# Reordering of the layer-0 attention pipeline around the shared PSUM bank for turned scores and turned weights

A Trainium2 kernel in raw Bass, reviewed for correctness before it was run.

## The reference

~~~python
import numpy as np
import jax
import jax.numpy as jnp
def _softmax(x, axis=-1):
    return jax.nn.softmax(x, axis=axis)
def _gelu(x):
    return jax.nn.gelu(x, approximate=True)
def _silu(x):
    return jax.nn.silu(x)
def _sigmoid(x):
    return jax.nn.sigmoid(x)
def _layernorm(x, axis=-1, eps=1e-05):
    m = jnp.mean(x, axis=axis, keepdims=True)
    v = jnp.var(x, axis=axis, keepdims=True)
    return (x - m) / jnp.sqrt(v + eps)
def _scatter_add(tgt, idx, src, axis=0):
    return tgt.at[idx].add(src)
def _segment_sum(src, seg, n):
    return jax.ops.segment_sum(src, seg, n)
kernel_name = 'mk_gnn_preln_d2_gnn_r32_10fe89'
def setup_inputs(seed: int=0):
    np.random.seed(seed)
    _w = jnp.asarray
    def _rec_inputs():
        import jax
        import jax.numpy as jnp
        _gk = jax.random.key(seed)
        x = -0.000202 + 1 * jax.random.normal(jax.random.fold_in(_gk, 1), (50000, 128), jnp.float32)
        src = jax.random.randint(jax.random.fold_in(_gk, 2), (50000,), 0, 50000, jnp.int32)
        dst = jax.random.randint(jax.random.fold_in(_gk, 3), (50000,), 0, 50000, jnp.int32)
        _o = jnp.argsort(dst, stable=True)
        src = src[_o]
        dst = dst[_o]
        edge_attr_64 = 0.000135552 + 1.00015 * jax.random.normal(jax.random.fold_in(_gk, 12), (50000, 64), jnp.float32)
        return (x, src, dst, edge_attr_64)
    x, src, dst, edge_attr_64 = _rec_inputs()
    def _L0_gnn_setup():
        import jax, jax.numpy as jnp
        import numpy as np
        import math
        N, D_IN, H, C = (50000, 128, 4, 32)
        E = 25000
        key = jax.random.key(seed)
        ks = jax.random.split(key, 12)
        s = 0.05
        inp = {'x': jax.random.normal(ks[0], (N, D_IN), dtype=jnp.float32), 'edge_index': jax.random.randint(ks[1], (2, E), 0, N, dtype=jnp.int32), 'Wq': jax.random.normal(ks[2], (D_IN, H * C), dtype=jnp.float32) * s, 'bq': jax.random.normal(ks[3], (H * C,), dtype=jnp.float32) * s, 'Wk': jax.random.normal(ks[4], (D_IN, H * C), dtype=jnp.float32) * s, 'bk': jax.random.normal(ks[5], (H * C,), dtype=jnp.float32) * s, 'Wv': jax.random.normal(ks[6], (D_IN, H * C), dtype=jnp.float32) * s, 'bv': jax.random.normal(ks[7], (H * C,), dtype=jnp.float32) * s, 'Wskip': jax.random.normal(ks[8], (D_IN, H * C), dtype=jnp.float32) * s, 'bskip': jax.random.normal(ks[9], (H * C,), dtype=jnp.float32) * s}
        return inp
    _L0_gnn_all = _L0_gnn_setup()
    _L0_gnn_in = {k: v for k, v in _L0_gnn_all.items() if k in ('Wq', 'bq', 'Wk', 'bk', 'Wv', 'bv', 'Wskip', 'bskip')}
    del _L0_gnn_all
    def _L1_gnn_setup():
        import jax, jax.numpy as jnp
        import numpy as np
        N_NODES = 50000
        N_EDGES = 25000
        D_FEAT = 128
        D_EDGE = 64
        EMBED = 128
        key = jax.random.key(seed)
        ks = jax.random.split(key, 6)
        node_features = jax.random.normal(ks[0], (N_NODES, D_FEAT), dtype=jnp.float32)
        senders = jax.random.randint(ks[1], (N_EDGES,), 0, N_NODES)
        receivers = jax.random.randint(ks[2], (N_EDGES,), 0, N_NODES)
        edge_features = jax.random.normal(ks[3], (N_EDGES, D_EDGE), dtype=jnp.float32)
        W_kernel = jax.random.normal(ks[4], (D_FEAT, 2 * EMBED), dtype=jnp.float32) * (2.0 / (D_FEAT + 2 * EMBED)) ** 0.5
        W_bias = jnp.zeros((2 * EMBED,), dtype=jnp.float32)
        We_kernel = jax.random.normal(ks[5], (D_EDGE, EMBED), dtype=jnp.float32) * (2.0 / (D_EDGE + EMBED)) ** 0.5
        We_bias = jnp.zeros((EMBED,), dtype=jnp.float32)
        return dict(node_features=node_features, senders=senders, receivers=receivers, edge_features=edge_features, W_kernel=W_kernel, W_bias=W_bias, We_kernel=We_kernel, We_bias=We_bias)
    _L1_gnn_all = _L1_gnn_setup()
    _L1_gnn_in = {k: v for k, v in _L1_gnn_all.items() if k in ('W_kernel', 'W_bias', 'We_kernel', 'We_bias')}
    del _L1_gnn_all
    return {'x': x, 'src': src, 'dst': dst, 'edge_attr_64': edge_attr_64, 'L0_gnn_Wq': _L0_gnn_in['Wq'], 'L0_gnn_bq': _L0_gnn_in['bq'], 'L0_gnn_Wk': _L0_gnn_in['Wk'], 'L0_gnn_bk': _L0_gnn_in['bk'], 'L0_gnn_Wv': _L0_gnn_in['Wv'], 'L0_gnn_bv': _L0_gnn_in['bv'], 'L0_gnn_Wskip': _L0_gnn_in['Wskip'], 'L0_gnn_bskip': _L0_gnn_in['bskip'], 'L1_gnn_W_kernel': _L1_gnn_in['W_kernel'], 'L1_gnn_W_bias': _L1_gnn_in['W_bias'], 'L1_gnn_We_kernel': _L1_gnn_in['We_kernel'], 'L1_gnn_We_bias': _L1_gnn_in['We_bias']}
def reference(x, src, dst, edge_attr_64, L0_gnn_Wq, L0_gnn_bq, L0_gnn_Wk, L0_gnn_bk, L0_gnn_Wv, L0_gnn_bv, L0_gnn_Wskip, L0_gnn_bskip, L1_gnn_W_kernel, L1_gnn_W_bias, L1_gnn_We_kernel, L1_gnn_We_bias):
    import jax
    import jax.numpy as jnp
    def _L0_gnn_ref(x, edge_index, Wq, bq, Wk, bk, Wv, bv, Wskip, bskip):
        import jax, jax.numpy as jnp
        import numpy as np
        import math
        N, D_IN, H, C = (50000, 128, 4, 32)
        E = 25000
        n = x.shape[0]
        q = (x @ Wq + bq).reshape(n, H, C)
        k = (x @ Wk + bk).reshape(n, H, C)
        v = (x @ Wv + bv).reshape(n, H, C)
        src, dst = (edge_index[0], edge_index[1])
        alpha = jnp.einsum('ehc,ehc->eh', q[dst], k[src]) / math.sqrt(C)
        amax = jax.ops.segment_max(alpha, dst, num_segments=n)
        ea = jnp.exp(alpha - amax[dst])
        denom = jax.ops.segment_sum(ea, dst, num_segments=n)
        alpha = ea / (denom[dst] + 1e-16)
        out = jax.ops.segment_sum(v[src] * alpha[:, :, None], dst, num_segments=n)
        out = out.reshape(n, H * C)
        out = out + (x @ Wskip + bskip)
        return out
    def _L1_gnn_ref(node_features, senders, receivers, edge_features, W_kernel, W_bias, We_kernel, We_bias):
        import jax, jax.numpy as jnp
        import numpy as np
        N_NODES = 50000
        N_EDGES = 25000
        D_FEAT = 128
        D_EDGE = 64
        EMBED = 128
        num_nodes = node_features.shape[-2]
        hW = node_features @ W_kernel + W_bias
        h_self, h = jnp.split(hW, 2, axis=-1)
        send_edges = h[senders]
        send_edges = send_edges + (edge_features @ We_kernel + We_bias)
        in_degree = jax.ops.segment_sum(jnp.ones_like(receivers), receivers, num_nodes).astype(jnp.float32)
        recv_degree = in_degree[receivers]
        send_edges = send_edges * jnp.clip(recv_degree, 1, None)[..., None]
        nodes = h_self + jax.ops.segment_sum(send_edges, receivers, num_nodes)
        return nodes
    edge_index = jnp.stack([src, dst])
    h = jnp.maximum(_layernorm(x, axis=-1), 0.0)
    x = x + _L0_gnn_ref(h, edge_index, L0_gnn_Wq, L0_gnn_bq, L0_gnn_Wk, L0_gnn_bk, L0_gnn_Wv, L0_gnn_bv, L0_gnn_Wskip, L0_gnn_bskip)
    h = jnp.maximum(_layernorm(x, axis=-1), 0.0)
    x = x + _L1_gnn_ref(h, src, dst, edge_attr_64, L1_gnn_W_kernel, L1_gnn_W_bias, L1_gnn_We_kernel, L1_gnn_We_bias)
    return x
_drawn_inputs = setup_inputs
def setup_inputs(seed=0):
    import zlib
    import numpy as np
    out = dict(_drawn_inputs(seed))
    spreads = {'L1_gnn_W_bias': (0.0, 0.1), 'L1_gnn_We_bias': (0.0, 0.1)}
    factors = {'L0_gnn_Wq': 8.0, 'L0_gnn_bq': 29.984, 'L0_gnn_Wk': 8.0, 'L0_gnn_bk': 64.0}
    for name, (base, spread) in spreads.items():
        noise = np.random.default_rng([zlib.crc32(name.encode()), seed]).standard_normal(out[name].shape)
        drawn = base * np.exp(spread * noise) if base else spread * noise
        out[name] = jnp.asarray(drawn.astype(out[name].dtype))
    for name, factor in factors.items():
        out[name] = (out[name] * factor).astype(out[name].dtype)
    return out
~~~

## The kernel before

This version passed the check below.

Parts that the change does not touch are left out, as marked.

~~~python
from contextlib import ExitStack
import numpy as np
import concourse.bass as bass
from concourse import mybir
from concourse.alu_op_type import AluOpType as ALU
F32 = mybir.dt.float32
BF16 = mybir.dt.bfloat16
I32 = mybir.dt.int32
ACT = mybir.ActivationFunctionType
AX_X = mybir.AxisListType.X
N, D, E, HEADS, DE = 50000, 128, 50000, 4, 64
CH = D // HEADS
NODES = 100
TILES = N // NODES
WIN = 128
B = 10
BATCHES = TILES // B
BH = B * HEADS
GROUP = B * NODES
STAT_SPANS = ((0, 12), (12, 25), (25, 37), (37, BATCHES))
HALF_UP = 12582912.0
EPS = 1e-5
BIG = 3.0e38
SCALE = 1.0 / float(np.sqrt(CH))
ROWS = 125
EROWS = E // ROWS
TG = TILES // ROWS
XW = D + 2
PB = 40
X_SLOTS = 6
KV_SLOTS = 3
PAIRS = PB // 2
LATE = 12
SEG = 2 * (WIN + 1)
EW = DE + 1
RSQRT_BITS = float(0x5F3759DF)
NEWTON = 3
STAT_STEPS = 4 + 3 * NEWTON + 1
NEVER = 2.0 * TILES
PARTS = (slice(0, 112), slice(112, ROWS))
LAST_PARTS = (slice(0, 96), slice(96, NODES))
FOURS = ((0, 4), (4, 8), (8, 10))
HALVES = ((0, 5), (5, 10))
N_ITEM = 8
ITEM = {"h0": 1, "h1": 2, "q0": 3, "q1": 4, "m0": 5, "q2": 6, "m1": 7, "m2": 8}
N_SOFT = 8
T_DVE = (STAT_STEPS + 8 + 1 + STAT_STEPS, 5)
T_ACT = (3, 2)
T_PE = (2, 2)
C_DVE = (STAT_STEPS + 16, 3)
C_ACT = (4, 2)
C_PE = (5, 2)
# ... lines 53 to 82 left out
def build(nc, x, edges, ea, Wq, bq, Wk, bk, Wv, bv, Ws, bs, W1, b1, We, be, out):
    x1 = nc.dram_tensor("x1_rows", (N, XW), F32, kind="Internal").ap()
    kv_rows = nc.dram_tensor("kv_rows", (N, 2 * D), F32, kind="Internal").ap()
    stat_rows = nc.dram_tensor("stat_rows", (N, 2), F32, kind="Internal").ap()
    seg_rows = nc.dram_tensor("seg_rows", (TILES, SEG), F32, kind="Internal").ap()
    edge_rows = nc.dram_tensor("edge_rows", (E, 2), I32, kind="Internal").ap()
    starts_dram = nc.dram_tensor("window_starts", (2 * TG, ROWS), I32, kind="Internal").ap()
    with ExitStack() as ctx:
        def sb(name, shape, dt=F32):
            return ctx.enter_context(nc.sbuf_tensor("sb_" + name, shape, dt))
        def bank(name):
            return ctx.enter_context(nc.psum_tensor("ps_" + name, [128, 512], F32))
        def sem(name):
            return ctx.enter_context(nc.semaphore(name))
        ident = sb("ident", [128, 128])
        iota = sb("iota", [128, NODES])
        ones = sb("ones", [128, 128])
# ... lines 100 to 116 left out
        mem_raw = sb("member", [128, 4 * B * NODES])
        vw_raw = sb("vw", [128, B * D])
        prod_raw = sb("prod", [128, B * D])
        hn_raw = sb("hn", [128, B * D])
# ... lines 121 to 126 left out
        member = mem_raw[:].rearrange("e (s t n) -> e s t n", s=4, t=B)
        vw = vw_raw[:].rearrange("e (t c) -> e t c", t=B)
        prod = prod_raw[:].rearrange("e (t c) -> e t c", t=B)
        hn = hn_raw[0:NODES, :].rearrange("n (t c) -> n t c", t=B)
        alpha = sb("alpha", [128, BH])
        segk = sb("segk", [BH, 2, SEG])
        fmax = sb("fmax", [BH, WIN])
        smax = sb("smax", [BH, WIN])
        dl = sb("dl", [BH, WIN])
        er = sb("er", [BH, WIN])
        fsum = sb("fsum", [BH, WIN])
        tot = sb("tot", [BH, WIN])
        tot_e = sb("tot_e", [BH, WIN])
        rtot = sb("rtot", [BH, WIN])
        wr = sb("wr", [BH, WIN])
        st = sb("st", [128, 2, 2 * B, 6])
        ssum = sb("ssum", [128, 2 * B])
# ... lines 144 to 165 left out
        hn1 = hn
        hs1 = vw
        haT = hT_raw[:, 0:3 * 8 * NODES].rearrange("c (g h t n) -> c g h t n", g=3, h=2, t=4)
        aeT = mT_raw[0:EW + 1, 0:2 * B * NODES].rearrange("c (s t n) -> c s t n", s=2, t=B)
# ... lines 170 to 300 left out
        class Attend:
            def __init__(self):
# ... lines 303 to 314 left out
                self.aT = s("alpha_turned")
                self.soft = s("softmax_step")
                self.exp = s("exp_done")
                self.wT = s("weights_turned")
                self.vw = s("values_weighed")
                self.agg = s("agg_ready")
                self.xo = s("x1_done")
# ... lines 322 to 362 left out
        P, A, R = Table(), Attend(), Message()
# ... lines 364 to 398 left out
        def _(sp):
# ... lines 400 to 500 left out
            def segments(k):
                wait(sp, A.soft, N_SOFT * (k - 1))
                if k == 0:
                    sp.wait_ge(seg_out, 16)
                rows = seg_rows[B * k:B * (k + 1), :].unsqueeze(1).to_broadcast([B, HEADS, SEG])
                sp.dma_start(segk[:, k % 2, :], rows).then_inc(A.seg[k % 2], 16)
            def store(m):
# ... lines 508 to 556 left out
            def features(k, found):
                if k == 0:
                    sp.wait_ge(A.vw, BATCHES)
                wait(sp, R.ae, 2 * (k - 3))
                for t, start in enumerate(found):
# ... lines 562 to 592 left out
        def _(pool):
            pool.memset(ones[:], 1.0).then_inc(const_made, 1)
            pool.memset(ident[:], 0.0).then_inc(const_made, 1)
            pool.iota(iota[:], pattern=[[1, NODES]], base=0, channel_multiplier=0,
                      allow_small_or_imprecise_dtypes=True).then_inc(const_made, 1)
# ... lines 598 to 605 left out
            pool.wait_ge(const_made, 7)
            pool.affine_select(out=ident[:], in_=ident[:], compare_op=ALU.not_equal, fill=1.0, base=0,
                               pattern=[[-1, 128]], channel_multiplier=1).then_inc(const_made, 1)
            def search_rows():
# ... lines 610 to 623 left out
            def gathers(k):
                wait(pool, A.vw, k - 3)
                for t in range(B):
                    if t == 5:
# ... lines 628 to 660 left out
        def _(dve):
# ... lines 662 to 711 left out
            def table_rows(b, j):
# ... lines 713 to 720 left out
                dve.tensor_tensor(kvp(b)[:, 2 * j:2 * j + 2, :],
                                  banks[2 + n % 4][0:ROWS, :].rearrange("p (t c) -> p t c", t=2),
                                  kvb[0:ROWS, :].unsqueeze(1).to_broadcast([ROWS, 2, 2 * D]), ALU.add
                                  ).then_inc(P.kv_sb, 1)
            def search_heads():
# ... lines 726 to 902 left out
            def members(k, part):
# ... lines 904 to 908 left out
                dve.tensor_tensor(member[:, k % 3, first:last, :],
                                  drel_all[:, B * k + first:B * k + last].unsqueeze(2)
                                  .to_broadcast([128, last - first, NODES]),
                                  iota[:].unsqueeze(1).to_broadcast([128, last - first, NODES]), ALU.is_equal
                                  ).then_inc(A.member, 1)
            def scores(k, g):
                first, last = FOURS[g]
                if g == 0:
                    dve.wait_ge(A.kv[k % 4], 16 * B * (k // 4 + 1))
                    wait(dve, A.alpha, k)
                dve.wait_ge(A.qe, 3 * k + g + 1)
                dve.tensor_tensor(prod[:, first:last, :],
                                  banks[3 + (3 * k + g) % 2][:, 0:(last - first) * D]
                                  .rearrange("e (t c) -> e t c", c=D),
                                  kvs[:, k % 4, first:last, 0:D], ALU.mult).then_inc(A.prod, 1)
            def head_sums(k):
                dve.wait_ge(A.prod, 3 * (k + 1))
                wait(dve, A.aT, k)
                dve.tensor_reduce(alpha[:], prod.rearrange("e t (h c) -> e (t h) c", h=HEADS), AX_X, ALU.add
                                  ).then_inc(A.alpha, 1)
            def soft_step(k, n):
                base = N_SOFT * k
                if n == 0:
                    dve.wait_ge(A.aT, k + 1)
                    dve.wait_ge(A.seg[k % 2], 16 * (k // 2 + 1))
                elif n == 3:
                    dve.wait_ge(A.exp, k + 1)
                else:
                    dve.wait_ge(A.soft, base + n)
                add_row, keep_row = segk[:, k % 2, 0:WIN + 1], segk[:, k % 2, WIN + 1:SEG]
                if n == 0:
                    ins = dve.tensor_tensor_scan(fmax[:], add_row[:, 0:WIN], banks[5][0:BH, 0:WIN], -BIG,
                                                 ALU.add, ALU.max)
                elif n == 1:
                    ins = dve.tensor_tensor_scan(smax[:, ::-1], add_row[:, 1:WIN + 1][:, ::-1], fmax[:, ::-1], -BIG,
                                                 ALU.add, ALU.max)
                elif n == 2:
                    wait(dve, A.exp, k)
                    ins = dve.tensor_tensor(dl[:], banks[5][0:BH, 0:WIN], smax[:], ALU.subtract)
                elif n == 3:
                    ins = dve.tensor_tensor_scan(fsum[:], keep_row[:, 0:WIN], er[:], 0.0, ALU.mult, ALU.add)
                elif n == 4:
                    ins = dve.tensor_tensor_scan(tot[:, ::-1], add_row[:, 1:WIN + 1][:, ::-1], fsum[:, ::-1], -BIG,
                                                 ALU.add, ALU.max)
                elif n == 5:
                    ins = dve.tensor_scalar(tot_e[:], tot[:], 1e-16, None, ALU.add)
                elif n == 6:
                    ins = dve.reciprocal(rtot[:], tot_e[:])
                else:
                    wait(dve, A.wT, k)
                    ins = dve.tensor_tensor(wr[:], er[:], rtot[:], ALU.mult)
                ins.then_inc(A.soft, 1)
            def weigh(k):
                dve.wait_ge(A.wT, k + 1)
                wait(dve, A.agg, 3 * k)
                dve.tensor_tensor(vw.rearrange("e t (h c) -> e (t h) c", h=HEADS),
                                  kvs[:, k % 4, :, D:2 * D].rearrange("e t (h c) -> e t h c", h=HEADS),
                                  banks[5][:, 0:BH].rearrange("e (t h) -> e t h", h=HEADS).unsqueeze(3)
                                  .to_broadcast([128, B, HEADS, CH]), ALU.mult).then_inc(A.vw, 1)
            def finish(k, g):
                first, last = FOURS[g]
                m = k // 2
                dve.wait_ge(A.agg, 3 * k + g + 1)
                if g == 0:
                    dve.wait_ge(A.xn[k % 5], 16 * (k // 5 + 1))
                    wait(dve, A.stored[m % 2], 16 * (m // 2))
                dve.tensor_tensor(xo[:, 2 * (m % 2) + k % 2, first:last, 0:D],
                                  banks[6 + (3 * k + g) % 2][0:NODES, 0:(last - first) * D]
                                  .rearrange("n (t c) -> n t c", c=D),
                                  xn[:, k % 5, first:last, :], ALU.add).then_inc(A.xo, 1)
            def x1_stats(k, g):
                first, last = FOURS[g]
                m = k // 2
                dve.wait_ge(A.xo, 3 * k + g + 1)
                if g == 0:
                    wait(dve, A.stat, STAT_STEPS * (m - 2) + 1)
                    if m < 2:
                        dve.wait_ge(P.stat, STAT_STEPS * PAIRS)
                for t in range(first, last):
                    ins = dve.bn_stats(st[0:NODES, m % 2, B * (k % 2) + t, :], xo[:, 2 * (m % 2) + k % 2, t, 0:D])
                if g == 2:
                    ins.then_inc(A.bn, 1)
            def x1_stat_step(m, n):
                if n == 0:
                    dve.wait_ge(A.bn, 2 * (m + 1))
                wait(dve, A.stat, STAT_STEPS * m + n)
                both = xo[:, 2 * (m % 2):2 * (m % 2) + 2, :, :]
                stat_math(n, st[0:NODES, m % 2, :, :], both[:, :, :, D].rearrange("n s t -> n (s t)"),
                          both[:, :, :, D + 1].rearrange("n s t -> n (s t)"), slice(0, 2 * B), NODES
                          ).then_inc(A.stat, 1)
            def step0(k):
                this, prev, nxt = real(k), real(k - 1), real(k + 1)
                m = (k - 3) // 2
                turn = k % 2 == 1 and 0 <= m < BATCHES // 2
                def stats(*numbers):
                    for n in numbers:
                        if turn:
                            x1_stat_step(m, n)
                if this:
                    scores(k, 0)
                stats(0)
                if this:
                    scores(k, 1)
                stats(1)
                if prev:
                    soft_step(k - 1, 0)
                stats(2)
                if prev:
                    soft_step(k - 1, 1)
                stats(3)
                if prev:
                    soft_step(k - 1, 2)
                stats(4)
                if nxt:
                    members(k + 1, 0)
                stats(5)
                if prev:
                    soft_step(k - 1, 3)
                stats(6)
                if prev:
                    soft_step(k - 1, 4)
                stats(7)
                if prev:
                    soft_step(k - 1, 5)
                stats(8)
                if prev:
                    soft_step(k - 1, 6)
                stats(9)
                if prev:
                    soft_step(k - 1, 7)
                stats(10)
                if this:
                    scores(k, 2)
                stats(11)
                if prev:
                    weigh(k - 1)
                stats(12)
                if this:
                    head_sums(k)
                stats(13)
                if nxt:
                    members(k + 1, 1)
                if prev:
                    finish(k - 1, 0)
                    finish(k - 1, 1)
                    x1_stats(k - 1, 0)
                    x1_stats(k - 1, 1)
                    finish(k - 1, 2)
                    x1_stats(k - 1, 2)
            def last_steps():
                k = BATCHES - 1
                m = k // 2
                def stats(n):
                    x1_stat_step(m - 1, n)
                scores(k, 0)
                scores(k, 1)
                for n in range(N_SOFT):
                    soft_step(k - 1, n)
                scores(k, 2)
                stats(0)
                weigh(k - 1)
                stats(1)
                head_sums(k)
                for n in range(N_SOFT):
                    stats(n + 2)
                    soft_step(k, n)
                finish(k - 1, 0)
                finish(k - 1, 1)
                weigh(k)
                finish(k - 1, 2)
                for n in range(10, STAT_STEPS):
                    stats(n)
                    if n < 13:
                        x1_stats(k - 1, n - 10)
                finish(k, 0)
                finish(k, 1)
                x1_stats(k, 0)
                x1_stats(k, 1)
                finish(k, 2)
                x1_stats(k, 2)
                for n in range(STAT_STEPS):
                    x1_stat_step(m, n)
            for k in range(-1, BATCHES - 1):
                step0(k)
            last_steps()
            def members1(k, first, last):
                if first == 0:
                    wait(dve, R.ae, 2 * (k - 3))
                    wait(dve, R.ha, 5 * (k - 3))
                    if k == 1:
                        dve.wait_ge(A.agg, 3 * BATCHES)
                for t in range(first, last):
                    n = B * k + t
                    ins = dve.tensor_scalar(member[:, (k + 3) % 4, t, :], iota[:], drel_all[:, n:n + 1],
                                            wdeg_all[:, n:n + 1], ALU.is_equal, ALU.mult)
                if last == B:
# ... lines 1105 to 1137 left out
            def step1(k):
                this, prev, nxt = real(k), real(k - 1), real(k + 1)
                if this:
                    features_out(k, 0)
                    rows_out(k, 0)
                if prev:
                    turned_out(k - 1, 2)
                if nxt:
                    members1(k + 1, 0, 2)
                if prev:
                    sums(k - 1, 1)
                if this:
                    rows_out(k, 1)
                    features_out(k, 1)
                if prev:
                    sums(k - 1, 2)
                if nxt:
                    members1(k + 1, 2, 4)
                if this:
                    rows_out(k, 2)
                if nxt:
                    members1(k + 1, 4, 6)
                if this:
                    rows_out(k, 3)
                    turned_out(k, 0)
                if nxt:
                    members1(k + 1, 6, 8)
                if this:
                    rows_out(k, 4)
                if nxt:
                    members1(k + 1, 8, B)
                if this:
                    sums(k, 0)
                    turned_out(k, 1)
# ... lines 1172 to 1194 left out
            def long_chunk0(c, tile, n):
# ... lines 1196 to 1228 left out
                dve.tensor_tensor(lt_vw[:, 0:D].rearrange("e (h c) -> e h c", h=HEADS),
                                  lt_kv[:, D:2 * D].rearrange("e (h c) -> e h c", h=HEADS),
                                  lt_vw[:, D:D + HEADS].unsqueeze(2).to_broadcast([ROWS, HEADS, CH]),
                                  ALU.mult).then_inc(S.dve, 1)
                dve.tensor_tensor(acc[:, 0:D].rearrange("n (h c) -> n h c", h=HEADS),
                                  acc[:, 0:D].rearrange("n (h c) -> n h c", h=HEADS),
                                  rescale[:].unsqueeze(2).to_broadcast([NODES, HEADS, CH]), ALU.mult)
                dve.tensor_tensor(acc[:, D:D + HEADS], acc[:, D:D + HEADS], rescale[:], ALU.mult).then_inc(S.dve, 1)
                dve.wait_ge(S.dve, base + 11)
                dve.wait_ge(S.pe, n * C_PE[0] + 5)
                dve.tensor_tensor(acc, acc, banks[6][0:NODES, 0:D + HEADS], ALU.add).then_inc(S.dve, 1)
            def long_finish0(i, tile, n):
# ... lines 1241 to 1246 left out
                dve.tensor_tensor(lt_xo[:, 0:D].rearrange("n (h c) -> n h c", h=HEADS),
                                  acc[:, 0:D].rearrange("n (h c) -> n h c", h=HEADS),
                                  lt_rden[:].unsqueeze(2).to_broadcast([NODES, HEADS, CH]), ALU.mult
                                  ).then_inc(S.dve_tile, 1)
                dve.wait_ge(S.dve_tile, base + 3)
# ... lines 1252 to 1262 left out
            def long_finish1(i, tile, n):
# ... lines 1264 to 1266 left out
                dve.scalar_tensor_tensor(lt_xo[:, 0:D], acc[:, 0:D], lt_deg[:], lt_skip,
                                         ALU.mult, ALU.add).then_inc(S1.dve_tile, 1)
            dve.wait_ge(A.vw, BATCHES)
            dve.memset(eaw[:, :, :, DE:DE + 1], 1.0).then_inc(ones_set, 1)
            dve.wait_ge(A.qe, 3 * BATCHES)
# ... lines 1272 to 1280 left out
        def _(act):
# ... lines 1282 to 1345 left out
            def exps(k):
                act.wait_ge(A.soft, N_SOFT * k + 3)
                nc.scalar.activation(er[:], dl[:], ACT.Exp, scale=SCALE).then_inc(A.exp, 1)
            def relus(k, first, last):
# ... lines 1350 to 1437 left out
        def _(pe):
            def table_turn(b, g):
# ... lines 1440 to 1443 left out
                for t in range(first, last):
                    ins = nc.tensor.transpose(banks[n % 2][:, (t - first) * ROWS:(t - first + 1) * ROWS],
                                              hp[:, b % 2, t, :], ident[0:ROWS, 0:ROWS])
                ins.then_inc(P.hT, 1)
            def table_project(b, g):
                first, last = FOURS[g]
                pe.wait_ge(P.hT_sb, 3 * b + g + 1)
                for t in range(first, last):
# ... lines 1452 to 1458 left out
                    if biased and t % 2 == 0:
# ... lines 1460 to 1462 left out
                        nc.tensor.matmul(banks[2 + n % 4][0:ROWS, :].rearrange("p (t c) -> p t c", t=2),
                                         ones_b[:, 0:ROWS],
                                         bsplit[:, D:3 * D].unsqueeze(1).to_broadcast([128, 2, 2 * D]),
                                         start=True, stop=False)
                    ins = nc.tensor.matmul(banks[2 + n % 4][0:ROWS, (t % 2) * 2 * D:(t % 2 + 1) * 2 * D],
# ... lines 1468 to 1472 left out
            def turn_starts():
                pe.wait_ge(search, 8)
                nc.tensor.transpose(banks[6][0:2 * TG, 0:ROWS], st_f[:], ident[0:ROWS, 0:ROWS]
                                    ).then_inc(starts_turned, 1)
            def turn_windows(n):
# ... lines 1478 to 1484 left out
                for g in range(TG):
                    ins = nc.tensor.transpose(banks[6 + n % 2][:, g * ROWS:(g + 1) * ROWS],
                                              (src_f, drel_f, cnt_f)[n][:, g, :], ident[0:ROWS, 0:ROWS])
                ins.then_inc(idx_turned, 1)
            pe.wait_ge(const_made, 8)
# ... lines 1490 to 1506 left out
                table_turn(b, 0)
                if b > 0:
                    table_project(b - 1, 2)
                table_turn(b, 1)
                table_project(b, 0)
                table_turn(b, 2)
                table_project(b, 1)
            table_project(PB - 1, 2)
            pe.wait_ge(bias_placed, 32)
            pe.wait_ge(bias_step, 8)
            def turn_h(k, i):
                first, last = HALVES[i]
                pe.wait_ge(A.relu, B * k + last)
                wait(pe, A.evac, N_ITEM * (k - 1) + ITEM[("m1", "m2")[i]])
                if k == 0:
                    pe.wait_ge(P.hT_sb, 3 * PB)
                for t in range(first, last):
                    ins = nc.tensor.transpose(banks[i][:, (t - first) * NODES:(t - first + 1) * NODES],
                                              hn[:, t, :], ident[0:NODES, 0:NODES])
                ins.then_inc(A.item, 1)
            def project_q(k, g):
                first, last = FOURS[g]
                pe.wait_ge(A.evac, N_ITEM * k + ITEM[("h0", "h1", "q0")[g]])
                if g == 0:
                    wait(pe, A.evac, N_ITEM * (k - 1) + ITEM["q2"])
                    if k == 0:
                        pe.wait_ge(P.kv_sb, copied_by_dve(5 * PB - 1))
                        pe.wait_ge(P.kv_act, copied_by_act(5 * PB - 1))
                ps = banks[(2, 0, 2)[g]]
                nc.tensor.matmul(ps[0:NODES, 0:(last - first) * D].rearrange("n (t c) -> n t c", c=D),
                                 ones_b[:, 0:NODES], bsplit[:, 0:D].unsqueeze(1).to_broadcast([128, last - first, D]),
                                 start=True, stop=False)
                for t in range(first, last):
                    ins = nc.tensor.matmul(ps[0:NODES, (t - first) * D:(t - first + 1) * D], hnT[:, k % 3, t, :],
                                           w0[:, 0, :], start=False, stop=t == last - 1)
                ins.then_inc(A.item, 1)
            def turn_member(k, g):
                first, last = FOURS[g]
                pe.wait_ge(A.member, 2 * k + (1, 2, 2)[g])
                pe.wait_ge(A.evac, N_ITEM * k + ITEM[("h1", "q1", "m0")[g]])
                for t in range(first, last):
                    ins = nc.tensor.transpose(banks[(1, 0, 1)[g]][0:NODES, (t - first) * WIN:(t - first + 1) * WIN],
                                              member[:, k % 3, t, :], ident[:])
                ins.then_inc(A.item, 1)
            def gather_q(k, g):
                first, last = FOURS[g]
                a = 3 * k + g
                pe.wait_ge(A.evac, N_ITEM * k + ITEM[f"m{g}"])
                if g == 2:
                    pe.wait_ge(A.evac, N_ITEM * k + ITEM["q2"])
                wait(pe, A.prod, a - 1)
                for t in range(first, last):
                    ins = nc.tensor.matmul(banks[3 + a % 2][:, (t - first) * D:(t - first + 1) * D],
                                           memberT[:, k % 2, t, :], qsb[:, k % 2, t, :], start=True, stop=True)
                ins.then_inc(A.qe, 1)
            def turn_alpha(k):
                pe.wait_ge(A.alpha, k + 1)
                wait(pe, A.vw, k)
                nc.tensor.transpose(banks[5][0:BH, 0:WIN], alpha[:], ident[:]).then_inc(A.aT, 1)
            def turn_weights(k):
                pe.wait_ge(A.soft, N_SOFT * (k + 1))
                nc.tensor.transpose(banks[5][:, 0:BH], wr[:], ident[0:BH, 0:BH]).then_inc(A.wT, 1)
            def skip(k, g):
                first, last = FOURS[g]
                a = 3 * k + g
                wait(pe, A.xo, a - 1)
                if a < 2:
                    pe.wait_ge(idx_all, 3)
                ps = banks[6 + a % 2]
                nc.tensor.matmul(ps[0:NODES, 0:(last - first) * D].rearrange("n (t c) -> n t c", c=D),
                                 ones_b[:, 0:NODES],
                                 bsplit[:, 3 * D:4 * D].unsqueeze(1).to_broadcast([128, last - first, D]),
                                 start=True, stop=False)
                for t in range(first, last):
                    nc.tensor.matmul(ps[0:NODES, (t - first) * D:(t - first + 1) * D], hnT[:, k % 3, t, :],
                                     w0[:, 3, :], start=False, stop=False)
            def aggregate(k, g):
                first, last = FOURS[g]
                pe.wait_ge(A.vw, k + 1)
                ps = banks[6 + (3 * k + g) % 2]
                for t in range(first, last):
                    ins = nc.tensor.matmul(ps[0:NODES, (t - first) * D:(t - first + 1) * D], member[:, k % 3, t, :],
                                           vw[:, t, :], start=False, stop=t == last - 1)
                ins.then_inc(A.agg, 1)
            def step0(k):
                this, prev, nxt = real(k), real(k - 1), real(k + 1)
                if nxt:
                    turn_h(k + 1, 0)
                    turn_h(k + 1, 1)
                    project_q(k + 1, 0)
                if this:
                    gather_q(k, 2)
                if nxt:
                    project_q(k + 1, 1)
                    turn_member(k + 1, 0)
                    project_q(k + 1, 2)
                if prev:
                    turn_weights(k - 1)
                    skip(k - 1, 0)
                    skip(k - 1, 1)
                    aggregate(k - 1, 0)
                    aggregate(k - 1, 1)
                    skip(k - 1, 2)
                    aggregate(k - 1, 2)
                if this:
                    turn_alpha(k)
                if nxt:
                    turn_member(k + 1, 1)
                    turn_member(k + 1, 2)
                    gather_q(k + 1, 0)
                    gather_q(k + 1, 1)
            def last_steps():
                k = BATCHES - 1
                gather_q(k, 2)
                turn_weights(k - 1)
                skip(k - 1, 0)
                skip(k - 1, 1)
                turn_alpha(k)
                aggregate(k - 1, 0)
                aggregate(k - 1, 1)
                turn_weights(k)
                skip(k - 1, 2)
                aggregate(k - 1, 2)
                skip(k, 0)
                skip(k, 1)
                aggregate(k, 0)
                aggregate(k, 1)
                skip(k, 2)
                aggregate(k, 2)
            for k in range(-1, BATCHES - 1):
                step0(k)
            last_steps()
            def features_sum(s, i):
                k = s.k
                n = 2 * k + i
                if i == 0:
                    pe.wait_ge(R.member, s.count(1, 1))
                    pe.wait_ge(R.ea[k % 4], s.fours(16 * B, 16 * B))
                wait(pe, R.ae_sb, s.count(2, i - 1))
                for t in range(5 * i, 5 * i + 5):
                    ins = nc.tensor.matmul(banks[2 + n % 2][0:EW, (t - 5 * i) * NODES:(t - 5 * i + 1) * NODES],
                                           eaw[:, k % 4, t, :], member[:, (k + 3) % 4, t, :], start=True, stop=True)
                ins.then_inc(R.ae, 1)
            def rows_sum(s, j):
                k = s.k
                n = 5 * k + j
                pe.wait_ge(R.relu, s.count(2 * B, 4 * j + 4))
                wait(pe, R.ha_sb, s.count(5, j - 1))
                for t in (2 * j, 2 * j + 1):
                    at = (t % 2) * NODES
                    nc.tensor.transpose(banks[n % 2][:, at:at + NODES], hn1[:, t, :], ident[0:NODES, 0:NODES])
                    ins = nc.tensor.matmul(banks[n % 2][:, at + 2 * NODES:at + 3 * NODES], hs1[:, t, :],
                                           member[:, (k + 3) % 4, t, :], start=True, stop=True)
                ins.then_inc(R.ha, 1)
            def project1(s, g):
                k = s.k
                first, last = FOURS[g]
                pe.wait_ge(R.ha_sb, s.count(5, last // 2))
                pe.wait_ge(R.ae_sb, s.count(2, (1, 2, 2)[g]))
                wait(pe, R.oT_sb, s.count(3, g - 1))
                to = banks[4 + (3 * k + g) % 2][:, 0:(last - first) * NODES].rearrange("c (t n) -> c t n", n=NODES)
                nc.tensor.matmul(to, w1[:, 0:D], haT[:, g, 0, 0:last - first, :], start=True, stop=False)
                nc.tensor.matmul(to, w1[:, D:2 * D], haT[:, g, 1, 0:last - first, :], start=False, stop=False)
                nc.tensor.matmul(to, weaug[0:EW + 1, 0:D], aeT[:, k % 2, first:last, :], start=False, stop=True
                                 ).then_inc(R.oT, 1)
            def turn_back(s, g):
# ... lines 1673 to 1676 left out
                for t in range(last - first):
                    ins = nc.tensor.transpose(banks[6 + (3 * k + g) % 2][0:NODES, t * D:(t + 1) * D],
                                              oT[:, g, t, :], ident[:])
                ins.then_inc(R.out, 1)
            def step1(s):
                before = s.plus(-1)
                this, prev = s.real(), before.real()
                if this:
                    features_sum(s, 0)
                    rows_sum(s, 0)
                if prev:
                    project1(before, 2)
                    turn_back(before, 1)
                if this:
                    rows_sum(s, 1)
                    features_sum(s, 1)
                if prev:
                    turn_back(before, 2)
                if this:
                    rows_sum(s, 2)
                    project1(s, 0)
# ... lines 1698 to 1701 left out
            def long_rows_projected(S):
                def before(i, tile, n):
                    pe.wait_ge(S.act_tile, i * T_ACT[S.n] + 1)
                    nc.tensor.transpose(banks[0][:, 0:NODES], lt_hn, ident[0:NODES, 0:NODES]).then_inc(S.pe_tile, 1)
                    pe.wait_ge(S.act_tile, i * T_ACT[S.n] + 2)
                    if S is S0:
# ... lines 1708 to 1716 left out
            def long_chunk0(c, tile, n):
                S, dve_base = S0, n * C_DVE[0] + (STAT_STEPS + 4)
                pe.wait_ge(S.act, n * C_ACT[0] + 1)
                nc.tensor.transpose(banks[0][:, 0:ROWS], lt_hs, ident[0:ROWS, 0:ROWS])
                nc.tensor.transpose(banks[7][0:NODES, 0:ROWS], lt_member, ident[0:ROWS, 0:ROWS]).then_inc(S.pe, 1)
                pe.wait_ge(S.act, n * C_ACT[0] + 2)
                kv = banks[3][0:ROWS, 0:2 * D]
# ... lines 1724 to 1727 left out
                for h in range(HEADS):
                    last = nc.tensor.transpose(banks[6][0:NODES, h * ROWS:(h + 1) * ROWS], masked[:, h, :],
                                               ident[0:ROWS, 0:ROWS])
                last.then_inc(S.pe, 1)
                pe.wait_ge(S.dve, dve_base + 5)
# ... lines 1733 to 1759 left out
_ORDER = ["x", "edges", "edge_attr_64", "L0_gnn_Wq", "L0_gnn_bq", "L0_gnn_Wk", "L0_gnn_bk", "L0_gnn_Wv", "L0_gnn_bv",
          "L0_gnn_Wskip", "L0_gnn_bskip", "L1_gnn_W_kernel", "L1_gnn_W_bias", "L1_gnn_We_kernel", "L1_gnn_We_bias"]
def kernel(**inputs):
# ... lines 1763 to 1769 left out
    args = [nc.dram_tensor(n, a.shape, mybir.dt.from_np(a.dtype), kind="ExternalInput").ap() for n, a in ins.items()]
    out = nc.dram_tensor("out_rows", (N, D), F32, kind="ExternalOutput").ap()
# ... lines 1772 to 1776 left out
~~~

## The change

The change shortens the dependency chain between consecutive batches of the attention layer. The turned softmax weights move to columns `WIN:WIN+BH` of bank 5, so they no longer overwrite the turned scores in columns `0:WIN`. The turn of the next batch's scores then waits only for the softmax step that last reads the old scores, and the turn of the weights takes over the wait on the weighing of values. On the vector engine `head_sums(k)` moves ahead of `weigh(k - 1)`, and on the tensor engine `turn_alpha(k)` moves ahead of the aggregates, so the next softmax can start earlier.

~~~diff
--- before.py
+++ after.py
@@ -962,9 +962,9 @@
                 dve.wait_ge(A.wT, k + 1)
                 wait(dve, A.agg, 3 * k)
                 dve.tensor_tensor(vw.rearrange("e t (h c) -> e (t h) c", h=HEADS),
                                   kvs[:, k % 4, :, D:2 * D].rearrange("e t (h c) -> e t h c", h=HEADS),
-                                  banks[5][:, 0:BH].rearrange("e (t h) -> e t h", h=HEADS).unsqueeze(3)
+                                  banks[5][:, WIN:WIN + BH].rearrange("e (t h) -> e t h", h=HEADS).unsqueeze(3)
                                   .to_broadcast([128, B, HEADS, CH]), ALU.mult).then_inc(A.vw, 1)
             def finish(k, g):
                 first, last = FOURS[g]
                 m = k // 2
@@ -1039,13 +1039,13 @@
                 stats(10)
                 if this:
                     scores(k, 2)
                 stats(11)
+                if this:
+                    head_sums(k)
+                stats(12)
                 if prev:
                     weigh(k - 1)
-                stats(12)
-                if this:
-                    head_sums(k)
                 stats(13)
                 if nxt:
                     members(k + 1, 1)
                 if prev:
@@ -1560,13 +1560,14 @@
                                            memberT[:, k % 2, t, :], qsb[:, k % 2, t, :], start=True, stop=True)
                 ins.then_inc(A.qe, 1)
             def turn_alpha(k):
                 pe.wait_ge(A.alpha, k + 1)
-                wait(pe, A.vw, k)
+                wait(pe, A.soft, N_SOFT * (k - 1) + 3)
                 nc.tensor.transpose(banks[5][0:BH, 0:WIN], alpha[:], ident[:]).then_inc(A.aT, 1)
             def turn_weights(k):
                 pe.wait_ge(A.soft, N_SOFT * (k + 1))
-                nc.tensor.transpose(banks[5][:, 0:BH], wr[:], ident[0:BH, 0:BH]).then_inc(A.wT, 1)
+                wait(pe, A.vw, k)
+                nc.tensor.transpose(banks[5][:, WIN:WIN + BH], wr[:], ident[0:BH, 0:BH]).then_inc(A.wT, 1)
             def skip(k, g):
                 first, last = FOURS[g]
                 a = 3 * k + g
                 wait(pe, A.xo, a - 1)
@@ -1603,14 +1604,15 @@
                 if prev:
                     turn_weights(k - 1)
                     skip(k - 1, 0)
                     skip(k - 1, 1)
+                if this:
+                    turn_alpha(k)
+                if prev:
                     aggregate(k - 1, 0)
                     aggregate(k - 1, 1)
                     skip(k - 1, 2)
                     aggregate(k - 1, 2)
-                if this:
-                    turn_alpha(k)
                 if nxt:
                     turn_member(k + 1, 1)
                     turn_member(k + 1, 2)
                     gather_q(k + 1, 0)
~~~

## The check

The check is the build for the chip, then a run in the instruction-level simulator with its race detector on. The run must end, and the outputs must be finite and agree with the reference within bounds. The ways it can end:

A. it passes
B. a data race: two accesses to the same memory (SBUF, PSUM or DRAM) that nothing orders, a PSUM bank conflict among them
C. a semaphore race: a wait that different increments can meet, or an increment or clear that is not ordered with a wait and can change what the wait sees
D. deadlock or hang: instructions wait on each other for ever, whether the build finds the cycle, the simulator stops, or the run times out
E. NaN or inf turns up in an output or on the way
F. wrong values: finite, but they differ from the reference by more than the check allows
G. a read of memory that was never written or still holds another tile's data, or an access out of bounds
H. the build refuses the kernel: no space, an operand or instruction that the hardware rules do not allow, or a check of the builder such as low-precision accumulation
I. the chip stops the program with an error

## The review, before the run

**Bank 5, by bytes.** The scores occupy `banks[5][0:BH, 0:WIN]`, partitions 0-39, columns 0-127. They are read by `soft_step(k, 0)` and `soft_step(k, 2)`. `turn_alpha(k)` now has `wait(pe, A.soft, N_SOFT * (k - 1) + 3)`, the increment of `soft_step(k - 1, 2)`, so the old scores are dead.

The weights occupy `banks[5][:, WIN:WIN + BH]`, columns 128-167, and are read only by `weigh`. `turn_weights(k)` waits for `A.vw` at `k`, so `weigh(k - 1)` is done. Writer and reader use the same slice, and 168 columns fit in 512. No byte is overwritten early.

**Bank 5, as a bank.** This is the place that deserves the least trust. The old `wait(pe, A.vw, k)` in `turn_alpha` kept the PE out of bank 5 until `weigh(k - 1)` had finished reading it. That wait has moved to `turn_weights`.

Take `step0(1)`. The DVE runs `scores(1, 2)`, `head_sums(1)` (`A.alpha` = 2), then `weigh(0)`, which needs `A.wT` >= 1 and reads all 128 partitions of bank 5. The PE runs `turn_weights(0)` (`A.wT` = 1), two skips, then `turn_alpha(1)`. That turn needs `A.alpha` >= 2 and `A.soft` >= 3, both possible before `weigh(0)` starts or ends. It writes partitions 0-39 of bank 5.

Nothing orders that PE write against the DVE read. They share a bank in quadrants 0 and 1. The Trainium skill's PSUM page says that different engines touching one bank and 32-partition quadrant at once collide even at disjoint columns, and that the hardware does not arbitrate. Different columns are therefore no protection.

The overlap is realistic. `weigh` handles 1280 elements per partition straight after `head_sums` when no statistics step intervenes, while the PE is released by that same `head_sums`. The pattern recurs for k = 1 to 48. In `last_steps` the DVE still issues `weigh(k - 1)` before `head_sums(k)`, so the final trip keeps the safe order.

**Other banks.** The visible layer-0 code treats whole banks as units. Banks 0-2 follow the `A.evac` item numbers, banks 3-4 use `wait(pe, A.prod, a - 1)`, and banks 6-7 use `wait(pe, A.xo, a - 1)`. Only bank 5 now has two engines in it without an order.

**Deadlock.** `head_sums(k)` needs `gather_q(k, 2)`, which precedes `turn_alpha(k)` on the PE, and `A.aT` >= k from the previous trip. `weigh(k - 1)` needs `turn_weights(k - 1)`, also earlier on the PE. The aggregates follow and wait for `A.vw`. No cycle was found, in `last_steps` either.

**Counts.** `A.alpha`, `A.aT`, `A.wT` and `A.vw` still rise once per batch, and `A.soft` eight times. For k = 0 the new soft threshold is -5 and the `A.vw` threshold is 0; the helper `wait` is already called with such values elsewhere.

**SBUF reuse.** `alpha` is guarded by `wait(dve, A.aT, k)`, `wr` by `wait(dve, A.wT, k)`, `vw` by `wait(dve, A.agg, 3 * k)`, and `prod` by the `A.alpha` wait in `scores`. Moving `head_sums` breaks none of these.

**Accumulation bits.** Bank 5 holds only complete transposes and no open group, so a bank-wide clear of written-bits destroys no partial sum.

**Operands and numerics.** `weigh` has one PSUM and one SBUF tensor input, as before. The arithmetic is unchanged, and every column read has been written.

The remaining doubt is whether the detector judges PSUM by bank or only by byte.

A 0.19, B 0.73, C 0.01, D 0.02, E 0.01, F 0.01, G 0.01, H 0.01, I 0.01

Forecast: B.

## The result

The version failed with a data race.

~~~text
PsumBankConflict: PSUM bank conflict (core 0): PE WRITE(ps_b5) and the earlier DVE READ(ps_b5) both use PSUM bank 5, partitions 0-31, and nothing orders them: the earlier instruction is DVE instruction #1021 and engine PE is only synchronized with DVE instructions through #1020. Two engines may not access one 2048-byte PSUM bank within the same 32-partition quadrant at the same time, reads included and whether or not their bytes overlap (here partitions 0-127 on DVE and 0-39 on PE): the bank is one single-ported RAM per partition and the hardware does not arbitrate. On trn2 the NEFF runs to completion and NRT reports TRAINIUM_NC_ERROR_TYPE_PSUM_COLLISION (NRT_EXEC_COMPLETED_WITH_ERR, code 1004), a colliding read can return corrupted data and a colliding Activation or DVE write is mostly dropped; measured for every pairing of a PE write, an Activation read or write and a DVE read or write in one block, clean across quadrants and across banks. Order the two with a semaphore wait, or put them on different banks. (neuron-cc's scheduler fences such pairs, in a pass concourse does not run; Tile serializes the accesses to each PSUM bank.)
Prior Instruction I-9946 : DVE TensorTensor wait:S[L0_weights_turned]>=1 out=[dt.float32@sb_vw_set:[[1280, 128], [1, 1280]]] in=[dt.float32@sb_kv_set+128:[[10240, 128], [256, 10], [1, 128]], dt.float32@ps_b5_set+128:[[512, 128], [1, 40], [0, 32]]] op=AluOpType.mult  update:S[L0_values_weighed]++1
Current Instruction I-22866 :  PE Matmult wait:S[L0_softmax_step]>=3 out=[dt.float32@ps_b5_set:[[512, 40], [1, 128]]] in=[dt.float32@sb_ident_set:[[128, 128], [1, 128]], dt.float32@sb_alpha_set:[[40, 128], [1, 40]]] start_tensor_calc=True stop_tensor_calc=True is_transpose=True tile_size=(128, 64) tile_position=(0, 0)  update:S[L0_alpha_turned]++1
~~~

## The repair

A later version passed the same check. Against the failing version:

~~~diff
--- before.py
+++ after.py
@@ -957,19 +957,19 @@
                 else:
                     wait(dve, A.wT, k)
                     ins = dve.tensor_tensor(wr[:], er[:], rtot[:], ALU.mult)
                 ins.then_inc(A.soft, 1)
             def weigh(k):
                 dve.wait_ge(A.wT, k + 1)
                 wait(dve, A.agg, 3 * k)
                 dve.tensor_tensor(vw.rearrange("e t (h c) -> e (t h) c", h=HEADS),
                                   kvs[:, k % 4, :, D:2 * D].rearrange("e t (h c) -> e t h c", h=HEADS),
-                                  banks[5][:, WIN:WIN + BH].rearrange("e (t h) -> e t h", h=HEADS).unsqueeze(3)
+                                  banks[5][:, 0:BH].rearrange("e (t h) -> e t h", h=HEADS).unsqueeze(3)
                                   .to_broadcast([128, B, HEADS, CH]), ALU.mult).then_inc(A.vw, 1)
             def finish(k, g):
                 first, last = FOURS[g]
                 m = k // 2
                 dve.wait_ge(A.agg, 3 * k + g + 1)
                 if g == 0:
                     dve.wait_ge(A.xn[k % 5], 16 * (k // 5 + 1))
                     wait(dve, A.stored[m % 2], 16 * (m // 2))
                 dve.tensor_tensor(xo[:, 2 * (m % 2) + k % 2, first:last, 0:D],
@@ -1555,24 +1555,23 @@
                 if g == 2:
                     pe.wait_ge(A.evac, N_ITEM * k + ITEM["q2"])
                 wait(pe, A.prod, a - 1)
                 for t in range(first, last):
                     ins = nc.tensor.matmul(banks[3 + a % 2][:, (t - first) * D:(t - first + 1) * D],
                                            memberT[:, k % 2, t, :], qsb[:, k % 2, t, :], start=True, stop=True)
                 ins.then_inc(A.qe, 1)
             def turn_alpha(k):
                 pe.wait_ge(A.alpha, k + 1)
-                wait(pe, A.soft, N_SOFT * (k - 1) + 3)
+                wait(pe, A.vw, k)
                 nc.tensor.transpose(banks[5][0:BH, 0:WIN], alpha[:], ident[:]).then_inc(A.aT, 1)
             def turn_weights(k):
                 pe.wait_ge(A.soft, N_SOFT * (k + 1))
-                wait(pe, A.vw, k)
-                nc.tensor.transpose(banks[5][:, WIN:WIN + BH], wr[:], ident[0:BH, 0:BH]).then_inc(A.wT, 1)
+                nc.tensor.transpose(banks[5][:, 0:BH], wr[:], ident[0:BH, 0:BH]).then_inc(A.wT, 1)
             def skip(k, g):
                 first, last = FOURS[g]
                 a = 3 * k + g
                 wait(pe, A.xo, a - 1)
                 if a < 2:
                     pe.wait_ge(idx_all, 3)
                 ps = banks[6 + a % 2]
                 nc.tensor.matmul(ps[0:NODES, 0:(last - first) * D].rearrange("n (t c) -> n t c", c=D),
                                  ones_b[:, 0:NODES],
~~~

## Which parts matter

Each of these was run through the same check:

- only the part of the repair at lines 966 to 966 (from `banks[5][:, WIN:WIN + BH].rearrange("e (t h) -> e t h", h=HEADS).unsqu`) of the failing version: read memory that it had not written, or went out of bounds ("RuntimeError: Attempt to read data for psum tensor ps_b5 (id: 6) accessed memory that's partially uninitialized")
- only the part of the repair at lines 1564 to 1564 (from `wait(pe, A.soft, N_SOFT * (k - 1) + 3)`) of the failing version: passed the check
- only the part of the repair at lines 1568 to 1569 (from `wait(pe, A.vw, k)`) of the failing version: read memory that it had not written, or went out of bounds ("RuntimeError: Attempt to read data for psum tensor ps_b5 (id: 6) accessed memory that's partially uninitialized")

## Why

The fault is the wait in `turn_alpha`. The change replaced `wait(pe, A.vw, k)` by `wait(pe, A.soft, N_SOFT * (k - 1) + 3)`. The new wait shows that the old scores in bank 5 are dead. It does not show that `weigh(k - 1)` has finished reading the turned weights, which lie in the same bank at `banks[5][:, WIN:WIN + BH]`.

The message fixes the trip. The PE instruction waits for `L0_softmax_step` at 3, and `N_SOFT * (k - 1) + 3` with `N_SOFT = 8` is 3 at k = 1, so it is `turn_alpha(1)`. The DVE instruction waits for `L0_weights_turned` at 1, which is `A.wT` at k + 1 with k = 0, so it is `weigh(0)`. Both belong to `step0(1)`.

In that step the DVE runs `head_sums(1)` and then `weigh(0)`. `stats(12)` emits nothing between them, because m = (1 - 3) // 2 = -1 makes `turn` false. The PE's last knowledge of the DVE is `A.alpha` at 2, raised by `head_sums(1)`. That agrees with the message: PE is synchronized through #1020, and the earlier instruction is #1021, the next one.

`weigh(0)` reads partitions 0-127 of bank 5 and `turn_alpha(1)` writes partitions 0-39. They meet in the first two 32-partition quadrants, of which the tool reports the first. Columns 0-127 against columns 128-167 make no difference, since the rule goes by bank and quadrant.

The weaker wait and the changes of order on the DVE and the PE together opened the gap. In `last_steps`, `weigh(k - 1)` still precedes `head_sums(k)`, so the `A.alpha` wait already lies behind the read. In `step0` the read now comes after the increment that releases the PE.

The repair's line in `turn_alpha`, back to `wait(pe, A.vw, k)`, removes the fault, and alone it passed the check. It is a cure, not a silencing: `A.vw` at k is raised by `weigh(k - 1)` itself, so the write now follows the read. The dropped softmax wait loses nothing. `weigh(k - 1)` needs `turn_weights(k - 1)`, which waits for `A.soft` at 8k, already past the step that last reads the scores.

The two slice lines have nothing to do with the fault. They move the weights back to columns `0:BH`, and they only work as a pair. With only the reader moved, `weigh` reads columns 0-39 on 128 partitions, where the scores fill only partitions 0-39. With only the writer moved, `weigh` reads columns 128-167, which neither turn fills. The earlier use of bank 5 by `table_project` covers `0:ROWS`, partitions 0-124, which fits the word "partially" in both messages. Both runs ended in a partially uninitialized read of `ps_b5`.

The removal of `wait(pe, A.vw, k)` from `turn_weights` is neutral once `turn_alpha(k)`, earlier on the PE, has the same wait. The new places of `head_sums` and `turn_alpha` stay in the passing versions.

Keeping the softmax wait and moving the weights to another bank, or putting `weigh` before `head_sums` again, might also remove the conflict; neither was run. How much speed the restored wait costs is not shown.

## On a chip

Yes, it can do harm. The tool message and the Trainium skill's PSUM page say that the bank does not arbitrate: the run ends with status 1004, and a colliding read mostly returns wrong data, which here would spoil the weights that `weigh` multiplies into `vw`. Whether the two instructions overlap in time on a chip in this kernel is not shown.

## The review in hindsight

The review forecast B and named the pair that the tool reported: the write of `turn_alpha(1)` against the read of `weigh(0)` in bank 5.

The deciding step was to examine bank 5 twice, first by bytes and then as a bank. By bytes everything was in order, and a review that ended there would have passed the change. Asking what the old `wait(pe, A.vw, k)` had also protected led to the gap.

Writing out both engines' order in `step0(1)` then showed that `A.alpha` at 2 is raised before `weigh(0)`. The review also saw that `last_steps` keeps the safe order.

Its 0.19 for a pass rested on doubt whether the detector judges by bank. The check's own wording, "a PSUM bank conflict among them", could have lowered that doubt. No step that the forecast rests on was wrong.

## What to carry to other kernels

When a change gives two values separate columns of one PSUM bank and then relaxes the wait between them, check the order again by bank and 32-partition quadrant, as the Trainium skill's PSUM page demands; disjoint columns do not separate two engines. When a wait is replaced by a weaker one, list every access that the old wait ordered, not only the one named as the reason for it. When instructions on one engine change places, check which earlier reads a semaphore raised by one of them still covers.
